# A change to a kernel

A Trainium2 kernel in raw Bass. Each change is traced through the code before it is run; then its result is given, and at the end why.

## The inputs

From the reference program:

~~~python
kernel_name = 'mk_gnn_ffn_d2_gnn_r32_2c0970'
~~~

The reference program's inputs, by name, type and shape:

~~~text
x: float32 [625, 512]
src: int32 [20625]
dst: int32 [20625]
node_vec1: float32 [625, 1]
L0_gnn_W1: float32 [512, 512]
L0_gnn_b1: float32 [512]
L0_gnn_W2: float32 [512, 512]
L0_gnn_b2: float32 [512]
L0_ffn_Wr: float32 [512, 8]
L0_ffn_br: float32 [8]
L0_ffn_W1: float32 [8, 512, 64]
L0_ffn_b1: float32 [8, 64]
L0_ffn_W2: float32 [8, 64, 512]
L0_ffn_b2: float32 [8, 512]
L1_gnn_f_w1: float32 [64, 16]
L1_gnn_f_b1: float32 [16]
L1_gnn_f_w2: float32 [16, 16]
L1_gnn_f_b2: float32 [16]
L1_gnn_s1_w: float32 [4, 16, 512]
L1_gnn_s1_b: float32 [4, 512]
L1_gnn_b1_w: float32 [4, 16, 512]
L1_gnn_b1_b: float32 [4, 512]
L1_gnn_wq: float32 [4, 512, 512]
L1_gnn_bq: float32 [4, 512]
L1_gnn_wk: float32 [4, 512, 512]
L1_gnn_bk: float32 [4, 512]
L1_gnn_wv: float32 [4, 512, 512]
L1_gnn_bv: float32 [4, 512]
L1_gnn_wo: float32 [4, 512, 512]
L1_gnn_bo: float32 [4, 512]
L1_gnn_s2_w: float32 [4, 16, 512]
L1_gnn_s2_b: float32 [4, 512]
L1_gnn_b2_w: float32 [4, 16, 512]
L1_gnn_b2_b: float32 [4, 512]
L1_gnn_m_w1: float32 [4, 512, 512]
L1_gnn_m_b1: float32 [4, 512]
L1_gnn_m_w2: float32 [4, 512, 512]
L1_gnn_m_b2: float32 [4, 512]
L1_ffn_Ws: float32 [512, 8]
L1_ffn_bs: float32 [8]
L1_ffn_W1: float32 [8, 512, 64]
L1_ffn_b1: float32 [8, 64]
L1_ffn_W2: float32 [8, 64, 512]
L1_ffn_b2: float32 [8, 512]
~~~

## The kernel

This version passes the check below. Parts that the changes do not touch are left out, as marked.

~~~python
from contextlib import ExitStack, contextmanager
import concourse.bass as bass
from concourse import mybir
F32 = mybir.dt.float32
F16 = mybir.dt.float16
I32 = mybir.dt.int32
U32 = mybir.dt.uint32
ALU = mybir.AluOpType
ACT = mybir.ActivationFunctionType
AX_X = mybir.AxisListType.X
WSCALE = 64.0
PSCALE = 1024.0
PASSES = ((0, 0), (1, 0), (0, 1))
DIGIT = 4096
MASKED = -1.0e30
FLOOR = -1.0e20
# ... lines 17 to 24 left out
        self.engine, self.sem, self.n = engine, sem, 0
# ... lines 26 to 29 left out
def build(nc, A, out, taps=None, upto=99):
    x_in = A["x"]
    T, D = x_in.shape
    P = 125
    NT = T // P
    K = D // 128
    E = A["L0_ffn_Wr"].shape[2]
    DFF = D // E
    NL = A["mod"].shape[0]
    C = A["f_w2"].shape[0]
    H = 4
# ... lines 41 to 47 left out
    HALF = (T + 1) // 2
    GROUPS = [(0, 3), (3, 2)]
    UNROLL = 5
    CHUNKS = [30] * 5 + [15]
    assert sum(CHUNKS) == NCH and max(CHUNKS) * P < DIGIT and (max(CHUNKS) * P) * DIGIT < 2 ** 24
    SEMS = ("x_loaded idx_loaded const_made chain_dve chain_act chain_pool onehot_ready onehot_used "
# ... lines 54 to 64 stand in the diff
    with ctx:
        S = {n: ctx.enter_context(nc.semaphore(n)) for n in SEMS}
# ... lines 67 to 70 left out
        def sb(name, shape, dt=F32):
            return ctx.enter_context(nc.sbuf_tensor(name, shape, dt))
        ps = ctx.enter_context(nc.psum_tensor("ps", [128, 8, 512], F32))
        def bank(b, p=128, n=512):
            return ps[0:p, b, 0:n]
        def pair(b, p, n):
            return ps[0:p, b:b + 2, :].rearrange("p b n -> p (b n)")[:, 0:n]
        def blocks(b, p):
            return pair(b, p, NT * 128).rearrange("p (t n) -> p t n", n=128)[:, :, 0:P]
        x = sb("x", [P, NT, D])
        xg = sb("xg", [P, NT, D])
# ... lines 82 to 84 left out
        lnc = sb("lnc", [P, NT, T])
# ... lines 86 to 88 left out
        bias_col = sb("bias_col", [128, 3, K])
        bias_row = sb("bias_row", [P, 3, D])
        a_T = sb("a_T", [128, 2, K, T], F16)
        b_T = sb("b_T", [128, 2, K, T], F16)
        fbuf = sb("fbuf", [128, 4, 375])
        cond = sb("cond", [81, T], F16)
        def row_stats(dve, chain, src, t):
            chain(nc.vector.bn_stats(stats[:, t, 2:8], src[:, t, :]))
            return nc.vector.bn_aggr(stats[:, t, 0:2], stats[:, t, 2:8])
        def inv_std(dve, chain, t0, t1, unit=1.0):
            V = nc.vector
            ve, r, q, h = (stats[:, t0:t1, i] for i in range(8, 12))
# ... lines 101 to 112 stand in the diff
        def cols(g):
            return slice(GROUPS[g][0] * P, (GROUPS[g][0] + GROUPS[g][1]) * P)
        def span(t):
            return slice(t * P, (t + 1) * P)
        def mat_to_T(dst, weights, act, m, g):
            n = len(PASSES) * K
            for i in range(n):
                (wp, ap), k = PASSES[i // K], i % K
                ins = nc.tensor.matmul(dst, weights[:, wp, k, m * 128:(m + 1) * 128], act[:, ap, k, cols(g)],
                                       start=i == 0, stop=i == n - 1)
            return ins
        def mat_to_rows(dst, weights, act, t, last=True):
            n = len(PASSES) * K
            for i in range(n):
                (ap, wp), k = PASSES[i // K], i % K
                ins = nc.tensor.matmul(dst, act[:, ap, k, span(t)], weights[:, wp, k, :],
                                       start=i == 0, stop=last and i == n - 1)
            return ins
        def load_w(eng, i, src, stg):
            eng.dma_start(stage[stg], src).then_inc(S[f"w_loaded{i}"], 16)
        def split_hi(i, stg):
            nc.scalar.wait_ge(S[f"w_loaded{i}"], 16)
            split_hi_now(i, stg)
        def split_hi_now(i, stg):
            nc.scalar.activation(w[i][:, 0], stage[stg], ACT.Copy, scale=WSCALE).then_inc(S[f"w_hi{i}"], 1)
        def split_lo(i, stg):
            nc.vector.wait_ge(S[f"w_hi{i}"], 1)
            nc.vector.scalar_tensor_tensor(w[i][:, 1], stage[stg], WSCALE, w[i][:, 0],
                                           ALU.mult, ALU.subtract).then_inc(S[f"w_lo{i}"], 1)
        graph = ExitStack()
        def gsb(name, shape, dt=F32):
            return graph.enter_context(nc.sbuf_tensor(name, shape, dt))
# ... lines 145 to 300 left out
        def evac_T(act, s, u, dst, src, m, where, func, scale=1.0, bias=None, slot_free=None):
            n = where.stop - where.start
            act.wait_ge(S[s + "_mm"], u + 1)
            if slot_free is not None:
                act.wait_ge(*slot_free)
            f = fbuf[:, u % 4, 0:n]
            if bias is None:
                nc.scalar.activation(f, src, func, scale=scale).then_inc(S[s + "_f"], 1)
            else:
                nc.scalar.activation(f, src, func, scale=scale, bias=bias).then_inc(S[s + "_f"], 1)
            act.wait_ge(S[s + "_f"], u + 1)
            nc.scalar.activation(dst[:, 0, m, where], f, ACT.Copy).then_inc(S[s + "_hi"], 1)
        def low_T(dve, s, u, dst, m, where):
            n = where.stop - where.start
            dve.wait_ge(S[s + "_hi"], u + 1)
            nc.vector.tensor_tensor(dst[:, 1, m, where], fbuf[:, u % 4, 0:n], dst[:, 0, m, where],
                                    ALU.subtract).then_inc(S[s + "_lo"], 1)
        def tr_bank(b):
            return ps[:, b, 0:K * P].rearrange("p (k n) -> p k n", k=K)
# ... lines 320 to 324 left out
        units8 = [(g, m) for g in range(2) for m in range(K)]
# ... lines 326 to 401 left out
        def experts(Wr, br, W1, b1, W2, b2, top, cap, i1, i2, last):
            moe = ExitStack()
            def msb(name, shape, dt=F32):
                return moe.enter_context(nc.sbuf_tensor(name + ("a" if cap else "b"), shape, dt))
# ... lines 406 to 417 left out
            before = msb("before", [P, 2, P], F16)
# ... lines 419 to 424 left out
            with nc.Block() as block:
                @block.sync
                def _(sp):
                    sp.dma_start(wr_f[:, :, :], Wr).then_inc(S["small_loaded"], 16)
                    sp.dma_start(br_row[:, :], br.partition_broadcast(P)).then_inc(S["small_loaded"], 16)
                    sp.dma_start(b2_f[:, :], b2).then_inc(S["small_loaded"], 16)
                    sp.dma_start(bias_row[:, 1, :], b1.partition_broadcast(P)).then_inc(
                        S["small_loaded"], 16)
                    if last:
# ... lines 434 to 443 stand in the diff
                            sp.dma_start(out[span(t), :], x[:, t, :]).then_inc(S["stored"], 16)
                        sp.wait_ge(S["stored"], 16 * NT)
# ... lines 446 to 454 left out
                def _(dve):
# ... lines 456 to 465 left out
                    V.tensor_tensor(wr[:, 1], wr_f[:, :, :], wr[:, 0], ALU.subtract).then_inc(S["small_lo"], 1)
                    chain(V.tensor_scalar(b2_f[:, :], b2_f[:, :], WSCALE, None, ALU.mult))
                    chain(V.tensor_copy(b2_p[:, 0, :], b2_f[:, :]))
                    V.tensor_tensor(b2_p[:, 1, :], b2_f[:, :], b2_p[:, 0, :], ALU.subtract).then_inc(S["small_lo"], 1)
# ... lines 470 to 535 left out
                    for t in range(NT):
                        dve.wait_ge(S["yt_hi2"], t + 1)
                        V.tensor_tensor(b_T[:, 1, :, span(t)], tr_bank(t % 2), b_T[:, 0, :, span(t)],
                                        ALU.subtract).then_inc(S["yt_lo2"], 1)
                    for t in range(NT):
                        dve.wait_ge(S["res1_mm"], t + 1)
# ... lines 542 to 549 stand in the diff
                        split_hi(i1, 0)
                        split_hi(i2, 1)
# ... lines 552 to 558 left out
                        nc.scalar.activation(hid[:, t % 2, :], hid[:, t % 2, :], ACT.Gelu).then_inc(S["gelu_done"], 1)
                    for t in range(NT):
# ... lines 561 to 570 stand in the diff
                        pe.wait_ge(S["norm1"], t + 1)
                        if t >= 2:
                            pe.wait_ge(S["yt_lo1"], t - 1)
# ... lines 574 to 576 left out
                    for t in range(NT):
                        pe.wait_ge(S["yt_lo1"], t + 1)
                        for i in range(n):
                            (ap, wp), k = PASSES[i // K], i % K
                            ins = nc.tensor.matmul(ps[0:P, 4, t * E:(t + 1) * E], a_T[:, ap, k, span(t)],
# ... lines 582 to 627 left out
        def nsb(name, shape, dt=F32):
            return net.enter_context(nc.sbuf_tensor(name, shape, dt))
        mod_f = nsb("mod_f", [81, 4, D])
        mod_p = nsb("mod_p", [81, 4, D], F16)
        q_T = nsb("q_T", [128, 2, K, T], F16)
        k_T = b_T
        v_p = nsb("v_p", [P, 2, NT, D], F16)
        GMAX = max(n for _, n in GROUPS) * P + 1
# ... lines 636 to 647 stand in the diff
        noise = flat[0:2 * NF, 2 * T:3 * T]
        cond_f = rows_s[:, :, :].rearrange("p a t -> p (a t)")[0:81, 0:T]
        e1_f = rows_s[:, :, :].rearrange("p a t -> p (a t)")[0:C, T:2 * T]
        emb = q_T[0:2 * NF, 0, 0:2, :]
# ... lines 652 to 656 left out
        f_w1 = b_T[0:2 * NF, 0, 0:2, 0:C]
# ... lines 658 to 725 stand in the diff
            @block.vector
            def _(dve):
# ... lines 728 to 753 left out
                for t in range(NT):
                    chain(row_stats(dve, chain, x, t))
                inv_std(dve, chain, 0, NT)
                dve.wait_ge(S["e_d"], 1)
                chain(V.tensor_copy(e1[:, 0, :], e1_f))
# ... lines 759 to 771 stand in the diff
                nc.scalar.activation(phase, phase, ACT.Sin).then_inc(S["e_b"], 1)
                act.wait_ge(S["e_e"], 1)
                nc.scalar.activation(e1_f, pair(0, C, T), ACT.Silu, scale=1 / WSCALE, bias=f_b[0:C, 1:2]).then_inc(
                    S["e_d"], 1)
# ... lines 776 to 783 stand in the diff
                for a, b in halves:
                    for i, (wp, ep) in enumerate(PASSES):
                        ins = nc.tensor.matmul(pair(0, C, T)[:, a:b], f_w1[:, wp, :], emb[:, ep, a:b],
                                               start=i == 0, stop=i == len(PASSES) - 1)
                ins.then_inc(S["e_e"], 1)
                pe.wait_ge(S["e_c"], 2)
                for a, b in halves:
                    for i, (wp, ep) in enumerate(PASSES):
# ... lines 792 to 807 stand in the diff
        last_of = {}
        for n, (g, h, i) in enumerate(s_units):
            last_of[g * H + h] = n
        v_parts, o_after = {}, {}
# ... lines 812 to 819 stand in the diff
                def _(sp):
# ... lines 821 to 848 stand in the diff
                        pool.wait_ge(S["v_f"], t + 1)
                        pool.wait_ge(S["v_hi"], t + 1)
                        nc.gpsimd.tensor_tensor(v_p[:, 1, t, :], y[:, t, :], v_p[:, 0, t, :],
                                                ALU.subtract).then_inc(S["v_lo"], 1)
                    for t in range(NT):
                        pool.wait_ge(S["norm2"], t + 1)
                        nc.gpsimd.tensor_tensor(xg[:, t, :], xg[:, t, :], bias_row[:, 2, :], ALU.add).then_inc(
                            S["resb2"], 1)
                @block.tensor
                def _(pe):
# ... lines 859 to 877 stand in the diff
                        g, h = heads[gh]
                        cells = GROUPS[g][1] * P
                        if part == 0:
                            pe.wait_ge(S["pt_lo"], last_of[gh] + 1)
                            if gh >= 2:
                                pe.wait_ge(S["o_f"], gh - 1)
                        c = len(PASSES) * NT
                        for i in range(c * part // parts, c * (part + 1) // parts):
                            (vp, pp), j = PASSES[i // NT], i % NT
                            ins = nc.tensor.matmul(bank(6 + gh % 2, 128, cells),
                                                   v_p[:, vp, j, h * DH:(h + 1) * DH],
# ... lines 889 to 899 stand in the diff
                        mat_to_rows(bank(2 + t % 2, P), w[2], a_T, t).then_inc(S["v_mm"], 1)
                    pe.wait_ge(S["a_lo"], len(qk_units))
# ... lines 902 to 950 stand in the diff
                    act.wait_ge(S["small_lo"], 1)
                    for u, (g, which, m) in enumerate(qk_units):
                        evac_T(act, "a", u, (q_T, k_T)[which], bank(QK_BANK[u % 4], 128, GROUPS[g][1] * P), m, cols(g),
# ... lines 954 to 964 stand in the diff
                               scale=1 / WSCALE, bias=bias_col[:, 2, m:m + 1],
                               slot_free=(S["c_lo"], u - 3) if u >= 4 else (S["o_lo"], 2 * H))
                    def prob_hi(n):
                        g, h, i = s_units[n]
                        act.wait_ge(S["pt_mm"], n + 1)
# ... lines 970 to 976 stand in the diff
                               scale=1 / PSCALE, slot_free=(S["o_lo"], gh - 3) if gh >= 4 else
                               (S["a_lo"], len(qk_units)))
                    def exps(n):
                        act.wait_ge(S["s_max"], n + 1)
                        A_(rows_s[:, n % 3, :], rows_s[:, n % 3, :], ACT.Exp, scale=-1.0, bias=soft[:, n % 3, 1:2],
                           accum_out=soft[:, n % 3, 2:3]).then_inc(S["s_exp"], 1)
# ... lines 983 to 1053 stand in the diff
                            prob_lo(n - 1)
                        for gh in o_after.get(n, ()):
                            low_T(dve, "o", gh, a_T, heads[gh][1], cols(heads[gh][0]))
# ... lines 1057 to 1087 stand in the diff
            return
        with nc.Block() as block:
# ... lines 1090 to 1092 left out
                    nc.vector.tensor_tensor(x[:, t, :], x[:, t, :], xg[:, t, :], ALU.add).then_inc(S["res1"], 1)
# ... lines 1094 to 1119 left out
    mod = np.zeros((nl, 81, 4, d), np.float32)
    for j, k in enumerate(("s1", "b1", "s2", "b2")):
        for at in (0, 32, 64):
# ... lines 1123 to 1128 left out
    for at in (0, 32, 64):
# ... lines 1130 to 1147 left out
    shape = inputs["x"].shape
# ... lines 1149 to 1152 left out
~~~

## The check

Each version is built for the chip and then run in the instruction-level simulator with its race detector on. The run must end, and the outputs must be finite and agree with the reference within bounds. A version can fail by a data race, a semaphore race, a deadlock, NaN or inf, wrong values, a read of memory that it has not written, or a refusal by the build. The simulator fills memory that was never written with NaN and refuses most reads of bytes that still belong to an earlier tile.

## Change 1, to the kernel above

~~~diff
--- before.py
+++ after.py
@@ -54,11 +54,11 @@
             "count_mm count_copied count_split count_added count_done xn_parts "
             "w_loaded0 w_loaded1 w_loaded2 w_loaded3 w_loaded4 w_loaded5 "
             "w_hi0 w_hi1 w_hi2 w_hi3 w_hi4 w_hi5 w_lo0 w_lo1 w_lo2 w_lo3 w_lo4 w_lo5 "
-            "small_loaded small_hi small_lo bias_loaded "
+            "small_loaded small_lo mod_hi0 mod_hi1 mod_lo0 mod_lo1 bias_loaded "
             "norm1 norm2 mod_mm1 mod_mm2 mod1 mod2 yt_mm1 yt_mm2 yt_hi1 yt_hi2 yt_lo1 yt_lo2 "
             "a_mm a_f a_hi a_lo b_mm b_f b_hi b_lo c_mm c_f c_hi c_lo "
             "v_mm v_f v_hi v_lo o_mm o_f o_hi o_lo res1_mm res2_mm res1 res2 resb1 resb2 "
-            "s_mm s_max s_exp s_inv s_prob pt_mm pt_hi pt_lo "
+            "s_mm s_max s_exp s_inv s_prob0 s_prob1 pt_mm pt_hi pt_lo "
             "r_mm r_lg r_exp r_w wt_mm wt_parts pos_mm pos_done gm gelu_done hm_done "
             "s_x e_a e_b e_c e_d e_e stored ln_c").split()
     ctx = ExitStack()
@@ -101,12 +101,15 @@
             chain(V.tensor_scalar(ve, stats[:, t0:t1, 1], EPS, None, ALU.add))
             chain(V.tensor_scalar(q.bitcast(I32), ve.bitcast(I32), 1, None, ALU.logical_shift_right))
             chain(V.tensor_scalar(r.bitcast(I32), q.bitcast(I32), -1.0, float(RSQRT_MAGIC), ALU.mult, ALU.add))
+            f = 1.0
             for i in range(3):
                 chain(V.tensor_tensor(q, r, r, ALU.mult))
                 chain(V.tensor_tensor(q, q, ve, ALU.mult))
-                u = unit if i == 2 else 1.0
-                chain(V.tensor_scalar(h, q, -0.5 * u, 1.5 * u, ALU.mult, ALU.add))
-                chain(V.tensor_tensor(r, r, h, ALU.mult))
+                if i < 2:
+                    chain(V.scalar_tensor_tensor(r, q, 3 / f ** 2, r, ALU.subtract, ALU.mult))
+                    f = -0.5 * f ** 3
+            chain(V.tensor_scalar(h, q, -0.5 * unit * f ** 3, 1.5 * unit * f, ALU.mult, ALU.add))
+            chain(V.tensor_tensor(r, r, h, ALU.mult))
         def norm(src, t, dst=None):
             return nc.vector.tensor_scalar((y if dst is None else dst)[:, t, :], src[:, t, :], stats[:, t, 0:1],
                                            stats[:, t, 9:10], ALU.subtract, ALU.mult)
@@ -434,10 +437,8 @@
                         load_w(sp, i1, W1, 0)
                         load_w(sp, i2, W2, 1)
                     else:
-                        for i, n in enumerate(("wq", "wk", "wv", "wo")):
-                            if i == 3:
-                                sp.wait_ge(S["w_lo0"], 1)
-                            load_w(sp, i, A["L1_gnn_" + n][0], i % 3)
+                        for i, n in enumerate(("wq", "wk", "wv")):
+                            load_w(sp, i, A["L1_gnn_" + n][0], i)
                     if last:
                         for t in range(NT):
                             sp.wait_ge(S["res1"], t + 1)
@@ -542,8 +543,8 @@
                         V.scalar_tensor_tensor(x[:, t, :], bank(2 + t % 2, P), 1 / WSCALE, x[:, t, :],
                                                ALU.mult, ALU.add).then_inc(S["res1"], 1)
                     if not last:
-                        for i in range(4):
-                            split_lo(i, i % 3)
+                        for i in range(3):
+                            split_lo(i, i)
                 @block.scalar
                 def _(act):
                     if last:
@@ -561,10 +562,8 @@
                         act.wait_ge(S["yt_mm2"], t + 1)
                         nc.scalar.activation(b_T[:, 0, :, span(t)], tr_bank(t % 2), ACT.Copy).then_inc(S["yt_hi2"], 1)
                     if not last:
-                        for i in range(4):
-                            if i >= 2:
-                                act.wait_ge(S["res1_mm"], NT)
-                            split_hi(i, i % 3)
+                        for i in range(3):
+                            split_hi(i, i)
                 @block.tensor
                 def _(pe):
                     for t in range(NT):
@@ -636,12 +635,15 @@
         p_T = nsb("p_T", [P, 2, 2, NT, GMAX], F16)
         rows_s = nsb("rows_s", [P, 3, T])
         soft = nsb("soft", [P, 3, 4])
-        def mod_hi(act):
-            nc.scalar.activation(mod_p[:, :, :], mod_f[:, :, :], ACT.Copy, scale=WSCALE).then_inc(S["small_hi"], 1)
-        def mod_lo(dve):
-            dve.wait_ge(S["small_hi"], 1)
-            nc.vector.scalar_tensor_tensor(mod_p[64:81], mod_f[64:81], WSCALE, mod_p[64:81],
-                                           ALU.mult, ALU.subtract).then_inc(S["small_lo"], 1)
+        def mod_hi(act, half):
+            own = slice(2 * half, 2 * half + 2)
+            nc.scalar.activation(mod_p[:, own, :], mod_f[:, own, :], ACT.Copy, scale=WSCALE).then_inc(
+                S[f"mod_hi{half}"], 1)
+        def mod_lo(dve, half):
+            own = slice(2 * half, 2 * half + 2)
+            dve.wait_ge(S[f"mod_hi{half}"], 1)
+            nc.vector.scalar_tensor_tensor(mod_p[64:81, own], mod_f[64:81, own], WSCALE, mod_p[64:81, own],
+                                           ALU.mult, ALU.subtract).then_inc(S[f"mod_lo{half}"], 1)
         flat = p_T[:, :, :, :, :].rearrange("p a b t n -> p (a b t n)").bitcast(F32)
         phase = flat[0:2 * NF, 0:T]
         turns = flat[0:2 * NF, T:2 * T]
@@ -658,68 +660,57 @@
         f_w2 = b_T[0:C, 0, 2:4, 0:81]
         freq_i = stats[0:2 * NF, NT - 1, 12:13].bitcast(I32)
         halves = ((0, 512), (512, T))
-        def modulate(dve, chain, t, j, base, sem):
-            dve.wait_ge(S[f"mod_mm{j}"], t + 1)
-            nc.vector.scalar_tensor_tensor(y[:, t, :], bank(base(t), P), WSCALE, y[:, t, :],
-                                           ALU.add, ALU.mult).then_inc(sem, 1)
-        def mod_rows(t, j, base):
-            nc.tensor.matmul(bank(base(t), P), cond[:, span(t)], mod_p[:, 2 * (j - 1), :],
+        def mod_rows(t, j, b):
+            nc.tensor.matmul(bank(b, P), cond[:, span(t)], mod_p[:, 2 * (j - 1), :],
                              start=True, stop=True).then_inc(S[f"mod_mm{j}"], 1)
-        def base1(t):
-            return 4 + t % 2
-        def base2(t):
-            return 2 + t % 3
-        def transposed(pe, t, j, b):
-            pe.wait_ge(S[f"mod{j}"], t + 1)
-            if t >= 2:
-                pe.wait_ge(S[f"yt_lo{j}"], t - 1)
+        def transposed(pe, t, i, j, b, b_free=0):
+            pe.wait_ge(S[f"mod{j}"], i + 1)
+            if b_free:
+                pe.wait_ge(S[f"yt_lo{j}"], b_free)
             for k in range(K):
-                nc.tensor.matmul(ps[:, b + t % 2, k * P:(k + 1) * P], y[:, t, k * 128:(k + 1) * 128],
+                nc.tensor.matmul(ps[:, b, k * P:(k + 1) * P], y[:, t, k * 128:(k + 1) * 128],
                                  ident[0:P, 0:P], is_transpose=True, start=k == 0, stop=False,
                                  skip_group_check=True)
             for k in range(K):
-                ins = nc.tensor.matmul(ps[:, b + t % 2, k * P:(k + 1) * P],
+                ins = nc.tensor.matmul(ps[:, b, k * P:(k + 1) * P],
                                        mod_p[:, 2 * j - 1, k * 128:(k + 1) * 128], cond[:, span(t)],
                                        start=False, stop=k == K - 1, skip_group_check=True)
             ins.then_inc(S[f"yt_mm{j}"], 1)
-        def high_rows(act, t, j, b, dst):
-            act.wait_ge(S[f"yt_mm{j}"], t + 1)
-            nc.scalar.activation(dst[:, 0, :, span(t)], tr_bank(b + t % 2), ACT.Copy, scale=1 / WSCALE).then_inc(
+        def high_rows(act, t, i, j, b, dst):
+            act.wait_ge(S[f"yt_mm{j}"], i + 1)
+            nc.scalar.activation(dst[:, 0, :, span(t)], tr_bank(b), ACT.Copy, scale=1 / WSCALE).then_inc(
                 S[f"yt_hi{j}"], 1)
-        def low_rows(dve, t, j, b, dst):
-            dve.wait_ge(S[f"yt_hi{j}"], t + 1)
-            nc.vector.scalar_tensor_tensor(dst[:, 1, :, span(t)], tr_bank(b + t % 2), 1 / WSCALE,
+        def low_rows(dve, t, i, j, b, dst):
+            dve.wait_ge(S[f"yt_hi{j}"], i + 1)
+            nc.vector.scalar_tensor_tensor(dst[:, 1, :, span(t)], tr_bank(b), 1 / WSCALE,
                                            dst[:, 0, :, span(t)], ALU.mult, ALU.subtract).then_inc(
                 S[f"yt_lo{j}"], 1)
-        def scale_rows(dve, chain, first, n, j, base, b, dst):
-            inv_std(dve, chain, first, first + n)
-            for t in range(first, first + n):
-                norm(xg, t).then_inc(S[f"norm{j}"], 1)
-                dve.wait_ge(S[f"norm{j}"], t + 1)
-                modulate(dve, chain, t, j, base, S[f"mod{j}"])
-                if t > first:
-                    low_rows(dve, t - 1, j, b, dst)
-            low_rows(dve, first + n - 1, j, b, dst)
-        def first_norm_pe(pe):
-            for t in range(NT):
-                if t >= 2:
-                    transposed(pe, t - 2, 1, 6)
-                mod_rows(t, 1, base1)
-            for t in range(NT - 2, NT):
-                transposed(pe, t, 1, 6)
-        def first_norm_act(act):
-            for t in range(NT):
-                high_rows(act, t, 1, 6, a_T)
+        def scale_rows(dve, t, i, j, b):
+            norm(xg, t).then_inc(S[f"norm{j}"], 1)
+            dve.wait_ge(S[f"norm{j}"], i + 1)
+            dve.wait_ge(S[f"mod_mm{j}"], i + 1)
+            nc.vector.scalar_tensor_tensor(y[:, t, :], bank(b, P), WSCALE, y[:, t, :],
+                                           ALU.add, ALU.mult).then_inc(S[f"mod{j}"], 1)
+        G0, G1 = (range(first, first + n) for first, n in GROUPS)
+        MOD_BANK = {0: 0, 1: 1, 2: 4, 3: 4, 4: 5}
+        TR_BANK = {0: 6, 1: 7, 2: 6, 3: 2, 4: 3}
+        def load_biases(sp, layer):
+            sp.dma_start(bias_col[:, :, :], A["L1_gnn_cols"][bass.ds(layer, 1)][0]).then_inc(S["bias_loaded"], 16)
+            for i, n in enumerate(("bv", "bo", "m_b2")):
+                sp.dma_start(bias_row[:, i, :], A["L1_gnn_" + n][bass.ds(layer, 1)][0].partition_broadcast(P)).then_inc(
+                    S["bias_loaded"], 16)
         with nc.Block() as block:
             @block.sync
             def _(sp):
                 for dst, src in ((noise, A["noise"].partition_broadcast(2 * NF)), (f_w1f[:, :], A["L1_gnn_f_w1"]),
                                  (f_w2f[:, :], A["f_w2"]), (f_b[:, :], A["f_b"]), (mod_f[:, :, :], A["mod"][0])):
                     sp.dma_start(dst, src).then_inc(S["small_loaded"], 16)
-                load_w(sp, 4, A["L1_gnn_m_w1"][0], 0)
-                load_w(sp, 5, A["L1_gnn_m_w2"][0], 1)
-                sp.wait_ge(S["w_loaded4"], 16)
-                sp.wait_ge(S["w_loaded5"], 16)
+                for i, n in enumerate(("wo", "m_w1", "m_w2")):
+                    load_w(sp, 3 + i, A["L1_gnn_" + n][0], i)
+                load_biases(sp, 0)
+                for i in range(3):
+                    sp.wait_ge(S[f"w_loaded{3 + i}"], 16)
+                sp.wait_ge(S["bias_loaded"], 64)
             @block.gpsimd
             def _(pool):
                 nc.gpsimd.iota(freq_i, [[1, 1]], base=1, channel_multiplier=1).then_inc(S["const_made"], 1)
@@ -759,13 +750,18 @@
                 V.tensor_tensor(e1[:, 1, :], e1_f, e1[:, 0, :], ALU.subtract).then_inc(S["e_c"], 1)
                 for t in range(NT):
                     chain(norm(x, t, dst=xg))
-                for t in range(NT):
+                for t in G0:
                     chain(row_stats(dve, chain, xg, t))
                 dve.wait_ge(S["e_d"], 2)
                 chain(V.tensor_copy(cond[:, :], cond_f))
                 chain(V.tensor_tensor(cond[32:32 + C, :], cond_f[32:32 + C, :], cond[32:32 + C, :], ALU.subtract))
-                mod_lo(dve)
-                scale_rows(dve, chain, 0, NT, 1, base1, 6, a_T)
+                mod_lo(dve, 0)
+                inv_std(dve, chain, G0.start, G0.stop)
+                for t in G0:
+                    scale_rows(dve, t, t, 1, MOD_BANK[t])
+                    if t:
+                        low_rows(dve, t - 1, t - 1, 1, TR_BANK[t - 1], a_T)
+                low_rows(dve, t, t, 1, TR_BANK[t], a_T)
             @block.scalar
             def _(act):
                 act.wait_ge(S["e_a"], 1)
@@ -776,8 +772,9 @@
                 act.wait_ge(S["e_e"], 2)
                 nc.scalar.activation(cond_f, pair(2, 81, T), ACT.Identity, scale=1 / WSCALE,
                                      bias=f_b[:, 0:1]).then_inc(S["e_d"], 1)
-                mod_hi(act)
-                first_norm_act(act)
+                mod_hi(act, 0)
+                for t in G0:
+                    high_rows(act, t, t, 1, TR_BANK[t], a_T)
             @block.tensor
             def _(pe):
                 pe.wait_ge(S["e_c"], 1)
@@ -792,16 +789,19 @@
                         ins = nc.tensor.matmul(pair(2, 81, T)[:, a:b], f_w2[:, wp, :], e1[:, ep, a:b],
                                                start=i == 0, stop=i == len(PASSES) - 1)
                 ins.then_inc(S["e_e"], 1)
-                pe.wait_ge(S["small_lo"], 1)
-                first_norm_pe(pe)
+                pe.wait_ge(S["mod_lo0"], 1)
+                for t in G0:
+                    mod_rows(t, 1, MOD_BANK[t])
+                for t in G0:
+                    transposed(pe, t, t, 1, TR_BANK[t], b_free=max(t - 1, 0))
         clear_all()
         if tap_x(3):
             net.close()
             return
         qk_units = [(g, which, m) for g in range(2) for which in range(2) for m in range(K)]
         QK_BANK = (6, 7, 0, 1)
-        C_BANK = (5, 4, 5, 4, 0, 1, 5, 4)
-        NEXT = ((0, 2), (1, 0), (2, 1), (3, 2))
+        C_BANK = (5, 4, 1, 0, 5, 4, 1, 0)
+        C_FREE = (None, None, ("res1", 4), ("res1", 5), ("c_f", 1), ("c_f", 2), ("c_f", 3), ("c_f", 4))
         heads = [(g, h) for g in range(2) for h in range(H)]
         s_units = [(g, h, i) for g, h in heads for i in range(GROUPS[g][1])]
         NS = len(s_units)
@@ -812,8 +812,10 @@
         for gh in range(2 * H):
             c = GROUPS[gh // H][1]
             for part in range(c):
-                v_parts.setdefault(min(last_of[gh] + 1 + part, NS), []).append((gh, part, c))
-            o_after.setdefault(min(last_of[gh] + c + 1, NS), []).append(gh)
+                v_parts.setdefault(min(last_of[gh] + 2 + part, NS), []).append((gh, part, c))
+            o_after.setdefault(min(last_of[gh] + 2 + c, NS), []).append(gh)
+        def probs_T(n):
+            return blocks(2 + 2 * (n % 2), P)
         with nc.Fori(0, NL) as layer:
             with nc.Block() as block:
                 @block.sync
@@ -821,28 +823,31 @@
                     nxt = sp.snap((layer + 1) % NL)
                     def of(name, which):
                         return A[name][bass.ds(which, 1)]
-                    sp.dma_start(bias_col[:, :, :], of("L1_gnn_cols", layer)[0]).then_inc(S["bias_loaded"], 16)
-                    for i, n in enumerate(("bv", "bo", "m_b2")):
-                        sp.dma_start(bias_row[:, i, :], of("L1_gnn_" + n, layer)[0].partition_broadcast(P)).then_inc(
-                            S["bias_loaded"], 16)
+                    sp.wait_ge(S["w_lo3"], 1)
+                    load_w(sp, 0, of("L1_gnn_wq", nxt)[0], 0)
+                    sp.wait_ge(S["w_lo4"], 1)
+                    load_w(sp, 1, of("L1_gnn_wk", nxt)[0], 1)
+                    sp.wait_ge(S["mod_lo1"], 1)
                     sp.dma_start(mod_f[:, :, :], of("mod", nxt)[0]).then_inc(S["small_loaded"], 16)
-                    load_w(sp, 0, of("L1_gnn_wq", nxt)[0], 2)
-                    sp.wait_ge(S["w_lo4"], 1)
-                    load_w(sp, 1, of("L1_gnn_wk", nxt)[0], 0)
                     sp.wait_ge(S["w_lo5"], 1)
-                    load_w(sp, 2, of("L1_gnn_wv", nxt)[0], 1)
+                    load_w(sp, 2, of("L1_gnn_wv", nxt)[0], 2)
                     sp.wait_ge(S["w_lo0"], 1)
-                    load_w(sp, 3, of("L1_gnn_wo", nxt)[0], 2)
+                    load_w(sp, 3, of("L1_gnn_wo", nxt)[0], 0)
                     sp.wait_ge(S["w_lo1"], 1)
-                    load_w(sp, 4, of("L1_gnn_m_w1", nxt)[0], 0)
+                    load_w(sp, 4, of("L1_gnn_m_w1", nxt)[0], 1)
+                    sp.wait_ge(S["resb2"], NT)
+                    sp.wait_ge(S["c_f"], len(units8))
+                    load_biases(sp, nxt)
                     sp.wait_ge(S["w_lo2"], 1)
-                    load_w(sp, 5, of("L1_gnn_m_w2", nxt)[0], 1)
-                    for i in (4, 5):
+                    load_w(sp, 5, of("L1_gnn_m_w2", nxt)[0], 2)
+                    for i in (3, 4, 5):
                         sp.wait_ge(S[f"w_loaded{i}"], 16)
+                    sp.wait_ge(S["bias_loaded"], 64)
                 @block.gpsimd
                 def _(pool):
-                    pool.wait_ge(S["bias_loaded"], 64)
-                    for t in range(NT):
+                    for t in range(NT):
+                        if t in G1:
+                            pool.wait_ge(S["norm1"], t - G1.start + 1)
                         nc.gpsimd.tensor_tensor(xg[:, t, :], xg[:, t, :], bias_row[:, 1, :], ALU.add).then_inc(
                             S["resb1"], 1)
                     for t in range(NT):
@@ -859,19 +864,19 @@
                     def score(n):
                         g, h, i = s_units[n]
                         t = GROUPS[g][0] + i
-                        if n >= 2:
-                            pe.wait_ge(S["s_max"], n - 1)
+                        if n:
+                            pe.wait_ge(S["s_max"], n)
                         for a, b in halves:
                             for j, (qp, kp) in enumerate(PASSES):
-                                ins = nc.tensor.matmul(pair(2 * (n % 2), P, T)[:, a:b], q_T[:, qp, h, span(t)],
+                                ins = nc.tensor.matmul(pair(0, P, T)[:, a:b], q_T[:, qp, h, span(t)],
                                                        k_T[:, kp, h, a:b], start=j == 0, stop=j == len(PASSES) - 1)
                         ins.then_inc(S["s_mm"], 1)
                     def prob_T(n):
-                        pe.wait_ge(S["s_prob"], n + 1)
-                        if n:
-                            pe.wait_ge(S["pt_lo"], n)
+                        pe.wait_ge(S[f"s_prob{n % 2}"], n // 2 + 1)
+                        if n >= 2:
+                            pe.wait_ge(S["pt_lo"], n - 1)
                         for j in range(NT):
-                            ins = nc.tensor.transpose(blocks(4, P)[:, j, :], rows_s[:, n % 3, span(j)],
+                            ins = nc.tensor.transpose(probs_T(n)[:, j, :], rows_s[:, n % 3, span(j)],
                                                       ident[0:P, 0:P])
                         ins.then_inc(S["pt_mm"], 1)
                     def times_v(gh, part, parts):
@@ -889,11 +894,23 @@
                                                    p_T[:, gh % 2, pp, j, 0:cells], start=i == 0, stop=i == c - 1)
                         if part == parts - 1:
                             ins.then_inc(S["o_mm"], 1)
+                    def times_wo(t):
+                        pe.wait_ge(S["o_lo"], H if t in G0 else 2 * H)
+                        if t >= 2:
+                            pe.wait_ge(S["res1"], t - 1)
+                        mat_to_rows(bank(t % 2, P), w[3], a_T, t).then_inc(S["res1_mm"], 1)
+                    for t in G1:
+                        mod_rows(t, 1, MOD_BANK[t])
                     for u, (g, which, m) in enumerate(qk_units):
                         if u >= 4:
                             pe.wait_ge(S["a_f"], u - 3)
+                        if u == 2 * K:
+                            pe.wait_ge(S["yt_lo1"], len(G1))
                         mat_to_T(bank(QK_BANK[u % 4], 128, GROUPS[g][1] * P), w[which], a_T, m, g).then_inc(
                             S["a_mm"], 1)
+                        if u == 5:
+                            for i, t in enumerate(G1):
+                                transposed(pe, t, i, 1, TR_BANK[t])
                     for t in range(NT):
                         if t >= 2:
                             pe.wait_ge(S["v_f"], t - 1)
@@ -902,49 +919,52 @@
                     pe.wait_ge(S["v_f"], NT)
                     score(0)
                     score(1)
-                    score(2)
                     for n in range(NS):
-                        prob_T(n)
-                        if n == 0:
+                        if n + 2 < NS:
+                            score(n + 2)
+                        if n == 2:
                             pe.wait_ge(S["v_lo"], NT)
                         for v in v_parts.get(n, ()):
                             times_v(*v)
-                        if n + 3 < NS:
-                            score(n + 3)
+                        prob_T(n)
+                    pe.wait_ge(S["s_max"], NS)
+                    pe.wait_ge(S["w_lo3"], 1)
+                    times_wo(0)
                     for v in v_parts[NS]:
                         times_v(*v)
-                    pe.wait_ge(S["s_max"], NS)
-                    for t in range(NT):
-                        pe.wait_ge(S["o_lo"], H if t < 3 else 2 * H)
-                        if t >= 2:
-                            pe.wait_ge(S["res1"], t - 1)
-                        mat_to_rows(bank(t % 2, P), w[3], a_T, t).then_inc(S["res1_mm"], 1)
-                        if t == 0:
-                            pe.wait_ge(S["pt_lo"], NS)
-                        if t >= 3:
-                            pe.wait_ge(S["mod2"], t - 2)
-                        mod_rows(t, 2, base2)
+                    times_wo(1)
+                    times_wo(2)
+                    pe.wait_ge(S["mod_lo1"], 1)
+                    for t in G0:
+                        mod_rows(t, 2, 2 + t)
+                    for t in G1:
+                        times_wo(t)
                     pe.wait_ge(S["o_f"], 2 * H)
                     pe.wait_ge(S["w_lo4"], 1)
-                    free = [None, ("mod2", 3), ("c_f", 1), ("c_f", 2), ("res1", NT), None, ("c_f", 3), ("c_f", 4)]
                     for g, (first, n) in enumerate(GROUPS):
                         for t in range(first, first + n):
-                            transposed(pe, t, 2, 6)
+                            transposed(pe, t, t, 2, 6 + t % 2, b_free=max(t - 1, 0))
+                        if g == 0:
+                            for t in G1:
+                                mod_rows(t, 2, 2 + t - G1.start)
                         pe.wait_ge(S["yt_lo2"], first + n)
                         for m in range(K):
                             u = g * K + m
-                            if free[u]:
-                                pe.wait_ge(S[free[u][0]], free[u][1])
+                            if C_FREE[u]:
+                                pe.wait_ge(S[C_FREE[u][0]], C_FREE[u][1])
                             mat_to_T(bank(C_BANK[u], 128, n * P), w[4], b_T, m, g).then_inc(S["c_mm"], 1)
                     pe.wait_ge(S["w_lo5"], 1)
-                    pe.wait_ge(S["mod2"], NT)
-                    for t in range(NT):
-                        pe.wait_ge(S["c_lo"], 4 if t < 3 else 8)
+                    for t in range(NT):
+                        pe.wait_ge(S["c_lo"], 4 if t in G0 else 8)
                         if t >= 2:
                             pe.wait_ge(S["res2"], t - 1)
                         mat_to_rows(bank(2 + t % 2, P), w[5], q_T, t).then_inc(S["res2_mm"], 1)
-                    pe.wait_ge(S["small_lo"], 2)
-                    first_norm_pe(pe)
+                        if t == 3:
+                            pe.wait_ge(S["mod_lo0"], 1)
+                            for k in G0:
+                                mod_rows(k, 1, MOD_BANK[k])
+                    for t in G0:
+                        transposed(pe, t, len(G1) + t, 1, TR_BANK[t], b_free=len(G1) + 1 if t == 2 else 0)
                 @block.scalar
                 def _(act):
                     A_ = nc.scalar.activation
@@ -954,11 +974,21 @@
                                ACT.Identity, scale=(SCORE if which == 0 else 1.0) / WSCALE,
                                bias=bias_col[:, which, m:m + 1],
                                slot_free=(S["a_lo"], u - 3) if u >= 4 else None)
-                        if u in (3, 7):
-                            split_hi_now(4 + u // 4, u // 4)
+                        if u == 5:
+                            for i, t in enumerate(G1):
+                                high_rows(act, t, i, 1, TR_BANK[t], a_T)
+                        if u in (3, 7, 11):
+                            split_hi_now(3 + u // 4, u // 4)
+                        if u == 9:
+                            mod_hi(act, 1)
                     for t in range(NT):
                         act.wait_ge(S["v_f"], t + 1)
                         A_(v_p[:, 0, t, :], y[:, t, :], ACT.Copy).then_inc(S["v_hi"], 1)
+                        if t in (0, 2):
+                            split_hi(t // 2, t // 2)
+                        if t == 3:
+                            act.wait_ge(S["small_loaded"], 16)
+                            mod_hi(act, 0)
                     def hidden(u):
                         g, m = units8[u]
                         evac_T(act, "c", u, q_T, bank(C_BANK[u], 128, GROUPS[g][1] * P), m, cols(g), ACT.Relu,
@@ -970,7 +1000,7 @@
                         gh = g * H + h
                         if gh >= 2 and i == 0:
                             act.wait_ge(S["o_mm"], gh - 1)
-                        A_(p_T[:, gh % 2, 0, :, span(i)], blocks(4, P), ACT.Copy).then_inc(S["pt_hi"], 1)
+                        A_(p_T[:, gh % 2, 0, :, span(i)], probs_T(n), ACT.Copy).then_inc(S["pt_hi"], 1)
                     def out_f(gh):
                         g, h = heads[gh]
                         evac_T(act, "o", gh, a_T, bank(6 + gh % 2, 128, GROUPS[g][1] * P), h, cols(g), ACT.Copy,
@@ -983,71 +1013,87 @@
                     def normalise(n):
                         act.wait_ge(S["s_inv"], n + 1)
                         A_(rows_s[:, n % 3, :], rows_s[:, n % 3, :], ACT.Copy, scale=soft[:, n % 3, 3:4]).then_inc(
-                            S["s_prob"], 1)
+                            S["s_prob0"], 1)
                     exps(0)
                     for n in range(NS):
+                        if n:
+                            prob_hi(n - 1)
+                        if n % 2 == 0:
+                            normalise(n)
                         if n + 1 < NS:
                             exps(n + 1)
-                        if n:
-                            prob_hi(n - 1)
-                        normalise(n)
                         for gh in o_after.get(n, ()):
                             out_f(gh)
                     prob_hi(NS - 1)
                     for gh in o_after[NS]:
                         out_f(gh)
-                    for t in range(NT):
-                        high_rows(act, t, 2, 6, b_T)
-                        if t == 2:
-                            for u in range(K):
-                                hidden(u)
-                    act.wait_ge(S["small_loaded"], 16)
-                    act.wait_ge(S["mod_mm2"], NT)
-                    mod_hi(act)
-                    act.wait_ge(S["res1_mm"], NT)
+                    for t in G0:
+                        high_rows(act, t, t, 2, 6 + t % 2, b_T)
+                    for u in range(K):
+                        hidden(u)
+                    for t in G1:
+                        high_rows(act, t, t, 2, 6 + t % 2, b_T)
                     for u in range(K, 2 * K):
                         hidden(u)
-                        split_hi(*NEXT[u - K])
-                    first_norm_act(act)
+                    split_hi(2, 2)
+                    for t in G0:
+                        high_rows(act, t, len(G1) + t, 1, TR_BANK[t], a_T)
                 @block.vector
                 def _(dve):
                     V = nc.vector
                     chain = Chain(dve, S["chain_dve"])
-                    dve.wait_ge(S["bias_loaded"], 64)
                     V.tensor_scalar(bias_col[:, 0, :], bias_col[:, 0, :], SCORE, None, ALU.mult).then_inc(
                         S["small_lo"], 1)
+                    for t in G1:
+                        chain(row_stats(dve, chain, xg, t))
+                    inv_std(dve, chain, G1.start, G1.stop)
+                    for i, t in enumerate(G1):
+                        scale_rows(dve, t, i, 1, MOD_BANK[t])
                     for u, (g, which, m) in enumerate(qk_units):
                         low_T(dve, "a", u, (q_T, k_T)[which], m, cols(g))
-                        if u in (3, 7):
-                            split_lo(4 + u // 4, u // 4)
+                        if u == 5:
+                            for i, t in enumerate(G1):
+                                low_rows(dve, t, i, 1, TR_BANK[t], a_T)
+                        if u in (3, 7, 11):
+                            split_lo(3 + u // 4, u // 4)
+                        if u == 9:
+                            mod_lo(dve, 1)
                     for t in range(NT):
                         dve.wait_ge(S["v_mm"], t + 1)
                         V.scalar_tensor_tensor(y[:, t, :], bank(2 + t % 2, P), 1 / WSCALE, bias_row[:, 0, :],
                                                ALU.mult, ALU.add).then_inc(S["v_f"], 1)
+                        if t in (1, 3):
+                            split_lo(t // 2, t // 2)
+                    mod_lo(dve, 0)
                     def row_max(n):
                         g, h, i = s_units[n]
                         t = GROUPS[g][0] + i
                         dve.wait_ge(S["s_mm"], n + 1)
                         if n >= 3:
                             dve.wait_ge(S["pt_mm"], n - 2)
-                        V.tensor_tensor_reduce(out=rows_s[:, n % 3, :], in0=pair(2 * (n % 2), P, T),
-                                               in1=lnc[:, t, :], scale=-1.0, scalar=-FLOOR, op0=ALU.add,
+                        V.tensor_tensor_reduce(out=rows_s[:, n % 3, :], in0=pair(0, P, T), in1=lnc[:, t, :], scale=-1.0, scalar=-FLOOR, op0=ALU.add,
                                                op1=ALU.min, accum_out=soft[:, n % 3, 1:2]).then_inc(S["s_max"], 1)
                     def inverse(n):
                         dve.wait_ge(S["s_exp"], n + 1)
                         chain(V.tensor_scalar(soft[:, n % 3, 2:3], soft[:, n % 3, 2:3], 1 / PSCALE, 1e-30, ALU.mult,
                                               ALU.max))
                         V.reciprocal(soft[:, n % 3, 3:4], soft[:, n % 3, 2:3]).then_inc(S["s_inv"], 1)
+                    def normalise(n):
+                        dve.wait_ge(S["s_inv"], n + 1)
+                        V.tensor_scalar(rows_s[:, n % 3, :], rows_s[:, n % 3, :], soft[:, n % 3, 3:4], None,
+                                        ALU.mult).then_inc(S["s_prob1"], 1)
                     def prob_lo(n):
                         g, h, i = s_units[n]
                         gh = g * H + h
                         dve.wait_ge(S["pt_hi"], n + 1)
-                        V.tensor_tensor(p_T[:, gh % 2, 1, :, span(i)], blocks(4, P), p_T[:, gh % 2, 0, :, span(i)],
+                        V.tensor_tensor(p_T[:, gh % 2, 1, :, span(i)], probs_T(n), p_T[:, gh % 2, 0, :, span(i)],
                                         ALU.subtract).then_inc(S["pt_lo"], 1)
                     row_max(0)
                     row_max(1)
                     for n in range(NS):
                         inverse(n)
+                        if n % 2:
+                            normalise(n)
                         if n + 2 < NS:
                             row_max(n + 2)
                         if n:
@@ -1057,31 +1103,40 @@
                     prob_lo(NS - 1)
                     for gh in o_after[NS]:
                         low_T(dve, "o", gh, a_T, heads[gh][1], cols(heads[gh][0]))
+                    def residual(t, j, b):
+                        dve.wait_ge(S[f"res{j}_mm"], t + 1)
+                        dve.wait_ge(S[f"resb{j}"], t + 1)
+                        V.scalar_tensor_tensor(xg[:, t, :], bank(b, P), 1 / WSCALE, xg[:, t, :],
+                                               ALU.mult, ALU.add).then_inc(S[f"res{j}"], 1)
                     for g, (first, n) in enumerate(GROUPS):
                         for t in range(first, first + n):
-                            dve.wait_ge(S["res1_mm"], t + 1)
-                            dve.wait_ge(S["resb1"], t + 1)
-                            V.scalar_tensor_tensor(xg[:, t, :], bank(t % 2, P), 1 / WSCALE, xg[:, t, :],
-                                                   ALU.mult, ALU.add).then_inc(S["res1"], 1)
+                            residual(t, 1, t % 2)
                             dve.wait_ge(S["res1"], t + 1)
                             chain(row_stats(dve, chain, xg, t))
-                        scale_rows(dve, chain, first, n, 2, base2, 6, b_T)
-                        if g == 0:
-                            continue
-                        for u in range(K):
-                            low_T(dve, "c", u, q_T, units8[u][1], cols(0))
-                    mod_lo(dve)
-                    for u in range(K, 2 * K):
-                        low_T(dve, "c", u, q_T, units8[u][1], cols(1))
-                        split_lo(*NEXT[u - K])
-                    for t in range(NT):
-                        dve.wait_ge(S["res2_mm"], t + 1)
-                        dve.wait_ge(S["resb2"], t + 1)
-                        V.scalar_tensor_tensor(xg[:, t, :], bank(2 + t % 2, P), 1 / WSCALE, xg[:, t, :],
-                                               ALU.mult, ALU.add).then_inc(S["res2"], 1)
+                        inv_std(dve, chain, first, first + n)
+                        for t in range(first, first + n):
+                            scale_rows(dve, t, t, 2, 2 + t - first)
+                            if t > first:
+                                low_rows(dve, t - 1, t - 1, 2, 6 + (t - 1) % 2, b_T)
+                        low_rows(dve, t, t, 2, 6 + t % 2, b_T)
+                        if g == 1:
+                            for u in range(2 * K):
+                                low_T(dve, "c", u, q_T, units8[u][1], cols(units8[u][0]))
+                    split_lo(2, 2)
+                    for t in G0:
+                        residual(t, 2, 2 + t % 2)
                         dve.wait_ge(S["res2"], t + 1)
                         chain(row_stats(dve, chain, xg, t))
-                    scale_rows(dve, chain, 0, NT, 1, base1, 6, a_T)
+                    inv_std(dve, chain, G0.start, G0.stop)
+                    i = len(G1)
+                    scale_rows(dve, 0, i, 1, MOD_BANK[0])
+                    residual(3, 2, 3)
+                    scale_rows(dve, 1, i + 1, 1, MOD_BANK[1])
+                    low_rows(dve, 0, i, 1, TR_BANK[0], a_T)
+                    residual(4, 2, 2)
+                    scale_rows(dve, 2, i + 2, 1, MOD_BANK[2])
+                    low_rows(dve, 1, i + 1, 1, TR_BANK[1], a_T)
+                    low_rows(dve, 2, i + 2, 1, TR_BANK[2], a_T)
             clear_all()
         net.close()
         if tap_x(4):
~~~

### Trace

**1. Hunks.**
- SEMS: `small_hi` becomes `mod_hi0/1`, `mod_lo0/1`; `s_prob` becomes `s_prob0/1`.
- `inv_std`: Newton steps fused, with host factor `f`.
- `experts` (sp, dve, act): three weights instead of four; the ACT wait on `res1_mm` is dropped.
- `mod_hi/mod_lo` work per half of `mod_p`.
- Helpers take an explicit bank and count; new `MOD_BANK`, `TR_BANK`, `load_biases`; pre-loop loads w3..5 and the biases.
- Pre-loop dve, act, pe: G0 only.
- `C_BANK`, `C_FREE`; `v_parts` and `o_after` shifted; `probs_T` uses banks 2-3 or 4-5.
- Loop sp: new load order, biases for `nxt`. Pool: `norm1` wait.
- PE: scores in banks 0-1, G1 norm moved to the loop top, new tail.
- ACT and DVE: splits moved, `normalise` alternates between engines, new tail.

Shapes: NCH=165 suggests nothing about T; GROUPS give NT=5, T=625, K=4, NS=20; G0=0..2, G1=3..4.

**2. `inv_std`.** With r=f·r̂, the fused step gives r(f²·ve·r̂² − 3/f²). At i=0, f=1: r(q−3) = −2·r̂', while `f = -0.5 * f ** 3` gives −0.5. So f is the inverse factor: r̂ = f·r. Newton: r̂' = −0.5 f³ r (q − 3/f²), which matches the constant and the update. Last step: r·(1.5f − 0.5f³q)·unit. Correct.

**3. `experts`, w[2] without the `res1_mm` wait.** `split_hi(2, 2)` writes `w[2]` when not last. ACT program order puts it after a wait on `yt_mm2` NT, but the `res1_mm` matmuls come later on PE. Do they read `w[2]` (if i2 = 2) or memory shared with it or with `stage[2]`? The removed wait covered `i >= 2`, which includes i=2, not only i=3. The call of `experts` with its i1, i2 and the PE body are left out. The printed removed line guarded `split_hi(2, 2)`, which still exists. With w0..w3 taken by wq..wo, the experts' own weights in the first call likely lived in w4 and w5, or in w2/w3 with this wait as the guard. A wait for `i >= 2` only has a purpose if `res1_mm` reads w[2] or w[3]. If W2 sits in w[3] and W1 in w[2], the wait at i=2 was conservative: W1's readers precede `yt_mm2` on PE. With i1=2, i2=3 the change stops writing w[3] and is safe; this reading fits the deliberate removal of i=3. The step stays open, since the deciding lines are unprinted.

**4. Pre-loop.** `mod_hi(act, 0)` reads `mod_f` after waits on `e_e`; `mod_hi` stood in the same position before. MOD banks 0, 1, 4: bank pair 0 was read by ACT (`e_d` 1), and PE waited on `e_c` 2, after DVE's wait on `e_d`. TR banks 6, 7, 6: t=2 waits `yt_lo1`≥1. `cond` is chained before `mod_lo`. `mod_lo` half 0 is followed by PE's `mod_lo0` wait. The new DMAs fill stage 0..2 and are awaited by sp. Stats for G0 are recomputed; G1 gets its stats at the loop top.

**5. Loop top.** PE `mod_rows` for t=3, 4 into banks 4, 5 (`mod_mm1` 1, 2) reads `mod_p[:,0]`. ACT later runs `mod_hi(act, 0)` at t==3 after `v_f`≥4, which follows `v_mm`, later on PE than the G1 `transposed` reads of `mod_p[:,1]`. Matmuls complete in order per the Trainium skill, "TensorE: Matmul & The Clock Gate". Pool waits `norm1` 1, 2 before writing `xg[3]`, `xg[4]`. G0 `xg` was last read before the block barrier. `transposed` into banks 2, 3 is drained before V matmuls by `yt_lo1`≥2 at u==8. ACT at u==5 waits `yt_mm1`, produced after `a_mm` 6: no cycle; PE u=4, 5 need `a_f` 1, 2 only.

**6. Weight splits.** `split_hi_now(3,0)` at u=3 writes w[3], free since the prior trip. sp waits `w_lo3` before reloading stage 0. `split_hi(0,0)` comes after `v_f`≥1, so all QK matmuls reading w[0], w[1] are done. `split_hi(2,2)` comes at the tail, long after `v_mm`. Cycle test: DVE `split_lo(0,0)` at t=1 needs `w_hi0`, which needs `v_f` 1 and the DMA: available. `split_lo(1)` at t=3 needs `v_f` 3. `mod_lo(dve,0)` needs `v_f` 4. `mod_f` is reloaded after `mod_lo1`, which follows `mod_hi1`. `small_loaded` reaches 16 from one DMA. `small_lo` waits for 1 only.

**7. Softmax pipeline.** PE: score(n+2) waits `s_max`≥n+2 (row_max(n+1)), issued by DVE in trip n−1 after inverse(n−1). row_max(n+2) in DVE trip n waits `pt_mm`≥n (prob_T(n−1)), which PE issues before score(n+2). prob_T(n) needs normalise(n): even on ACT (count n/2+1), odd on DVE. ACT trip n: prob_hi(n−1), normalise, exps(n+1) needs row_max(n+1). No cycle. `soft` slot: row_max(n+2) overwrites the bias of n−1, whose exp finished before `pt_mm` n. inverse(n+3) overwrites the scale read by normalise(n), ordered through `pt_mm`→`s_max`→`s_exp`. `probs_T` banks are freed by `pt_lo`≥n−1; bank 2-3 by `v_f` NT, 4-5 by `mod1` waits.

**8. `v_parts`.** last_of = 2, 5, 8, 11, 13, 15, 17, 19. gh0 parts at 4, 5, 6, out at 7. Part 0 waits `pt_lo`≥3, from DVE trip 3, which needs `s_mm` 6 (score(5), PE trip 3). Fine. `p_T` reuse: gh2 i=0 is n=6; prob_hi(6) waits `o_mm`≥1, produced in PE trip 6. G1: gh4 parts 15, 16; gh6 starts n=16, needs `o_mm` 5 from trip 16. gh6 parts 19, 20; gh7 both at 20. prob_hi(18) needs `o_mm` 6: gh5 parts 17, 18. Part 0 of gh6 (trip 19) waits `o_f`≥5: out_f(4) in ACT trip 17. gh7 waits `o_f` 6: out_f(5) in trip 19. gh2 part 0 (trip 10) needs `o_f` 1, trip 7. gh5 (17) needs out_f(3) at ACT 16; gh4 (15) needs out_f(2) at 13. Keys [NS] exist. `times_wo(0)` needs `o_lo` 4 from DVE trip 16. All satisfiable.

**9. Tail banks.** `mod_rows(t,2,2+t)` writes banks 2, 3, 4, which held probs_T(18), (19). gh7 part 0 waited `pt_lo`≥20 earlier. The G1 `mod_rows` into 2, 3 follow `transposed(2)`, which waited `mod2`≥3. DVE group 1 needs `mod_mm2` 4, PE needs `yt_lo2` 2: no cycle. C banks: u0 bank 5 free, u1 bank 4 by `mod2` 3, u2 bank 1 by `res1` 4, u3 bank 0 by `res1` 5. ACT hidden(0..3) precedes G1 `high_rows`; hidden(4) waits `c_lo` 1, after low_rows(4). `q_T` and fbuf guarded by `o_lo` 8. res2 into 2, 3: `c_lo` 4 follows scale_rows(4) on DVE; PE waited `mod2` 5 in `transposed`. `mod_rows` into 0, 1, 4 at t==3: `c_lo` 8 was awaited, so `c_f` 8 is done. `norm1`, `mod1`, `mod_mm1` counts continue at 3..5. TR 6, 7 freed by `yt_lo2` 5; `a_T` overwrite follows all `res1_mm`.

**10. Biases.** `load_biases` waits `resb2` NT and `c_f` 8: these cover rows 1, 2 (pool) and `bias_col`. Row 0, read by DVE, is covered by `w_lo1`, after `v_f` 4 only; t=4 is covered through `c_f`. `y` rewritten by norm2 after `v_lo` NT via PE. `bias_col[:,0]` is scaled once per trip on fresh data.

**11. Weighing.** No printed fault is found. The riskiest new accesses are `split_hi(2, 2)` in `experts`, closed by the `yt_hi2`-loop wait on `yt_mm2`, and `mod_rows` into bank 4, closed by `pt_lo`≥20. A pass is forecast.

Verdict before the run: it passes the check (chance of passing: 66 in 100).

### Result

The version passed the check.

## Why change 1 passed

A near version failed with a data race:

~~~text
PsumBankConflict: PSUM bank conflict (core 0): DVE READ(ps) and the earlier PE WRITE(ps) both use PSUM bank 3, partitions 0-31, and nothing orders them: the earlier instruction is PE instruction #1734 and engine DVE is only synchronized with PE instructions through #1731.
Prior Instruction I-3275 :  PE Matmult out=[dt.float32@ps_set+1920:[[4096, 125], [1, 125]]] in=[dt.float16@b_T_set+2500:[[5000, 128], [1, 125]], dt.float16@q_T_set+125:[[5000, 128], [1, 125]]] start_tensor_calc=False stop_tensor_calc=True tile_size=(128, 128) tile_position=(0, 0) 
[cut]
~~~

From that version to this one (the hunks that bear on the fault; 13 others are left out):

~~~diff
--- before.py
+++ after.py
@@ -814,18 +813,8 @@
             c = GROUPS[gh // H][1]
             for part in range(c):
-                v_parts.setdefault(min(last_of[gh] + 1 + part, NS), []).append((gh, part, c))
-            o_after.setdefault(min(last_of[gh] + c + 1, NS), []).append(gh)
-        flat_ps = ps[:, :, :].rearrange("p b n -> p (b n)")
-        def five(at):
-            return flat_ps[0:P, at * NT * 128:(at + 1) * NT * 128].rearrange("p (t n) -> p t n", n=128)[:, :, 0:P]
+                v_parts.setdefault(min(last_of[gh] + 2 + part, NS), []).append((gh, part, c))
+            o_after.setdefault(min(last_of[gh] + 2 + c, NS), []).append(gh)
         def probs_T(n):
-            return five(n % 2)
-        def scores(n):
-            return five(2 + n % 2)
-        def by_bank(n):
-            cut = 4 - (2 + n % 2) * NT % 4
-            return (0, cut), (cut, NT)
-        def by_block(v):
-            return v.rearrange("p (t n) -> p t n", n=P)
+            return blocks(2 + 2 * (n % 2), P)
         with nc.Fori(0, NL) as layer:
             with nc.Block() as block:
@@ -876,11 +865,10 @@
                         g, h, i = s_units[n]
                         t = GROUPS[g][0] + i
-                        if n >= 2:
-                            pe.wait_ge(S["s_max"], n - 1)
-                        for a, b in by_bank(n):
+                        if n:
+                            pe.wait_ge(S["s_max"], n)
+                        for a, b in halves:
                             for j, (qp, kp) in enumerate(PASSES):
-                                ins = nc.tensor.matmul(scores(n)[:, a:b, :], q_T[:, qp, h, span(t)],
-                                                       by_block(k_T[:, kp, h, a * P:b * P]), start=j == 0,
-                                                       stop=j == len(PASSES) - 1)
+                                ins = nc.tensor.matmul(pair(0, P, T)[:, a:b], q_T[:, qp, h, span(t)],
+                                                       k_T[:, kp, h, a:b], start=j == 0, stop=j == len(PASSES) - 1)
                         ins.then_inc(S["s_mm"], 1)
                     def prob_T(n):
@@ -1084,6 +1072,5 @@
                         if n >= 3:
                             dve.wait_ge(S["pt_mm"], n - 2)
-                        V.tensor_tensor_reduce(out=by_block(rows_s[:, n % 3, :]), in0=scores(n),
-                                               in1=by_block(lnc[:, t, :]), scale=-1.0, scalar=-FLOOR, op0=ALU.add,
+                        V.tensor_tensor_reduce(out=rows_s[:, n % 3, :], in0=pair(0, P, T), in1=lnc[:, t, :], scale=-1.0, scalar=-FLOOR, op0=ALU.add,
                                                op1=ALU.min, accum_out=soft[:, n % 3, 1:2]).then_inc(S["s_max"], 1)
                     def inverse(n):
~~~

The tightest place is the PSUM layout of the softmax loop. The rule comes from the Trainium skill, "PSUM — Partial Sum Buffer": two engines on one bank × quadrant at once collide, even on disjoint columns. The message agrees.

The near version packed 640-column regions with `five(at)`. `scores(0)` covers columns 1280 to 1919 (banks 2 and 3), and `scores(1)` starts at 1920, still in bank 3. The named matmul, `ps_set+1920` with `q_T_set+125` and `b_T_set+2500`, is the last pass of the first block of `score(1)`. That score had no wait, because the guard was `if n >= 2`. The DVE read is likely `row_max(0)`, which is ordered only after `score(0)` through `s_mm`.

The original kernel had the same wait, but alternated whole bank pairs with `pair(2 * (n % 2), P, T)`.

This version puts every score in `pair(0, P, T)`, banks 0 and 1, and `if n: pe.wait_ge(S["s_max"], n)` holds `score(n)` until `row_max(n-1)` has finished reading them. `probs_T` takes `blocks(2 + 2 * (n % 2), P)`, banks 2-3 or 4-5, so no bank is shared between regions. On the chip: not run.

The trace in hindsight. Step 7 decided it: it quoted the `s_max` wait and the freeing of the `probs_T` banks, but used the wait to exclude a cycle and did not name it as the guard of banks 0-1. Step 11 ranked other accesses as riskiest.

Step 9 is false in "PE needs `yt_lo2` 2": before the G1 `mod_rows` PE needs 1 (`b_free` of `transposed` at t=2), and after them 3. Both counts come from DVE's group 0, so no cycle arises.

Steps 3 and 11 rested on left-out lines and guessed i1=2, i2=3. The simulator run shows no race at `split_hi(2, 2)`, without confirming those indices.

To carry over. When a change moves or repacks PSUM regions that PE writes while DVE or ACT reads a neighbour, convert each region's first and last column to bank numbers. For every shared bank, find the wait that orders the two engines, including on the first trips, where a guard such as `if n >= 2` skips it.
